# A change to a kernel

A Trainium2 kernel in raw Bass. Each change is traced through the code before it is run; then its result is given, and at the end why.

## The inputs

From the reference program:

~~~python
kernel_name = 'mk_macaron_d1_jaxref_r8_aa1f4d'
~~~

The reference program's inputs, by name, type and shape:

~~~text
L0_attn_x: float32 [4, 512, 256]
L0_attn_W_in: float32 [256, 256]
L0_attn_W_out: float32 [256, 256]
L0_attn_log_A: float32 [32, 8]
L0_attn_W_dt: float32 [32, 256]
L0_attn_b_dt: float32 [32]
L0_ffn_gate_w: float32 [16, 256]
L0_ffn_gate_b: float32 [16]
L0_ffn_w1_shared: float32 [256, 176]
L0_ffn_w2_shared: float32 [176, 256]
L0_ffn_w3_shared: float32 [256, 176]
L0_ffn_w1_routed: float32 [16, 256, 176]
L0_ffn_w2_routed: float32 [16, 176, 256]
L0_ffn_w3_routed: float32 [16, 256, 176]
~~~

## The kernel

This version passes the check below. Parts that the changes do not touch are left out, as marked.

~~~python
import concourse.bass as bass
from concourse import mybir
from contextlib import ExitStack
import numpy as np
B, T, D = 4, 512, 256
H = 176
NE, TOPK = 16, 4
HEADS = 32
P = 128
N = B * T
NT = N // P
DC = D // P
# ... lines 13 to 36 left out
SHARED_BEHIND = (0, 5, 13, 21, 32)
MEASURED = 7
SCALED = ((0, 4), (4, 8), (8, EARLY_TILES))
TABLE_AFTER = 76
SH_BEFORE, SH_ENDS, SH_LAST = 1, 12, NT
HID_AHEAD = 6
SUMS_AFTER = {12: (0, 1), 13: (2, 3), 14: (4, 5, 6, 7)}
CHAIN_HIGHS = {1: (6, 7, 8, 9), 5: (10,), 8: (11,)}
PICK_HIGHS = {0: 12, 2: 13, 4: 14, 6: 15}
LATE_AFTER = (6, 8, 10, 12)
ROUTED = ((0, NT - 3), (NT - 3, NT))
LAST_SILU = NT - 4
X_GROUPS = ((0, 4), (4, 8), (8, NT))
EPS = 1e-5
ROUND = float(2 ** 23 * P)
W13 = DC * 2 * H
W2C = 2 * D
WE = W13 + W2C
GS = 2 * H + NE
WSH = DC * GS + W2C
# ... lines 57 to 63 stand in the diff
MW = 3 * DC * D
UP_AGAIN = [sum(e >= MAMBA_E for e in u) for u in (DVE_UP, POOL_UP)]
SET_SIGMOID, SET_SQRT, SET_LN_EXP, SET_SILU = 2, 3, 6, 18
C_ID, C_TOK, C_IE, C_SEG, C_ONE, C_GB, C_MB = 0, 128, 144, 160, 176, 177, 193
NCST = C_MB + 4
H_TRI, H_ONE, H_I4 = 0, 128, 256
H_EV = H_I4 + TOPK * P
NHCST = H_EV + 2
def build(nc, x_d, w13r_d, w2r_d, w13s_d, w2s_d, wm_d, cst_d, hcst_d, out_d):
    f32, f32r, f16, i32, u32 = (mybir.dt.float32, mybir.dt.float32r, mybir.dt.float16,
                                mybir.dt.int32, mybir.dt.uint32)
    ALU = mybir.AluOpType
    ACT = mybir.ActivationFunctionType
    AX = mybir.AxisListType
    ds = bass.ds
    ctx = ExitStack()
    with ctx:
        def sb(name, shape, dt=f32):
            return ctx.enter_context(nc.sbuf_tensor(name, shape, dt))
        def sem(name):
# ... lines 84 to 89 left out
        w_routed = sb("w_routed", [P, NE, 2, WE], f32r)
        w_shared = sb("w_shared", [P, 2, WSH], f32r)
# ... lines 92 to 95 left out
        stage = [sb("stage0", [P, WSH]), sb("stage1", [P, WE])]
        xres = sb("xres", [P, NT, D])
        r_base = -(-nc.sbuf_base // 32) * 32
        ring_r = sb("ring_r", [P, 2048], f32r)
        raw_ring = nc.alloc_sbuf_tensor_at("raw_ring", [P, 2048], f32, offset=r_base)
        ring_f = sb("ring_f", [P, 2048])
        ring_x = sb("ring_x", [P, 1024], f32r)
        xT = [[ring[:, (b * 2 + h) * 256:(b * 2 + h + 1) * 256] for h in range(2)] for ring in (ring_r, ring_x) for b in range(2)]
        hT = [[ring_r[:, 1024 + (b * 2 + h) * 256:1024 + (b * 2 + h + 1) * 256] for h in range(2)] for b in range(2)]
        ring_g = sb("ring_g", [P, (XG - UN) * D])
        xg = [ring_f[:, k * D:(k + 1) * D] for k in range(UN)] + [ring_g[:, k * D:(k + 1) * D] for k in range(XG - UN)]
        hid = [ring_f[:, 1024 + b * 2 * P:1024 + (b + 1) * 2 * P] for b in range(2)]
        up = [stage[1][:, 512 + b * H:512 + (b + 1) * H] for b in range(2)]
        yb = [ring_f[:, 1536 + b * D:1536 + (b + 1) * D] for b in range(2)]
        ring_h = ring_f[:, :].bitcast(f16)
        oh = ring_h[:, 2048:3072].rearrange("p (t k e) -> p t k e", t=NT, k=TOPK)
        prod = ring_f[:, 0:1024].rearrange("p (t k e) -> p t k e", t=NT, k=TOPK)
# ... lines 113 to 116 left out
                          [picks[b].rearrange("p (s k) -> p s k", k=TOPK) for b in (0, 2, 4)])
        pickB, pickS = ([picks[b].rearrange("p (k s) -> p k s", k=TOPK) for b in (h, h + 2, 4 + h)] for h in range(2))
        cst = sb("cst", [P, NCST])
        hcst = sb("hcst", [P, NHCST], f16)
        ident = cst[:, C_ID:C_ID + P]
        w2_shared = raw_shared[0:HC, 1, DC * GS:WSH]
        i4 = hcst[:, H_I4:H_EV].rearrange("p (s k) -> p s k", k=TOPK)
        hTe = [raw_ring[0:HC, b * 256:(b + 1) * 256] for b in range(3)]
        sh_out = [raw_ring[:, 768 + b * D:768 + (b + 1) * D] for b in range(4)]
        hTs = [raw_ring[0:HC, b * 512:(b + 1) * 512] for b in range(4)]
        lg = sb("lg", [P, NT, NE])
        lg_room = lg[:, :, :].rearrange("p t e -> p (t e)")
        stats = lg_room[:, 0:NT * 6].rearrange("p (t s) -> p t s", s=6)
        mv = lg_room[:, NT * 6:NT * 8].rearrange("p (t s) -> p t s", s=2)
        veps = lg_room[:, NT * 8:NT * 9]
        ntmp = lg_room[:, NT * 9:NT * 10]
        rstd = sb("rstd", [P, NT])
        nmr = sb("nmr", [P, NT])
        rt = [stage[0], stage[1]]
        si = sb("si", [P, NT * TOPK], i32)
# ... lines 137 to 142 stand in the diff
        r1 = lambda a, b: rt[1][:, a:b]
        te = r0(1104, 1104 + NT_TE)[0:1, :].bitcast(i32)
        lohi = r0(1040, 1104).bitcast(f16)
        v8 = r0(0, 128).rearrange("p (t k) -> p t k", k=8)
        i8 = r0(128, 256).bitcast(u32).rearrange("p (t k) -> p t k", k=8)
        wsum = r0(320, 336)
        rawlg = r1(0, 256)
        by_expert = lambda a: a.rearrange("p (e t) -> p e t", e=NE)
        in_order = lambda a: a.rearrange("p (e t) -> p t e", e=NE)
        by_block = lambda a: a.rearrange("p (t e) -> p t e", e=NE)
        segments, rank = r1(0, 256), r1(0, 256)
        step_up, taken = ring_f[:, 0:256], ring_f[:, 0:256]
        whole_pad = ring_f[:, 0:NE * (NT + 1)].rearrange("p (e t) -> p e t", e=NE)
        counted, nth, waiting = ring_f[:, 272:528], ring_f[:, 272:528], ring_f[:, 0:256]
        current = ring_f[:, 528:528 + NE * NT + 1]
        teq = r1(1128, 1128 + NT_TE).bitcast(f16).rearrange("p (h s) -> p h s", h=2)
        m_w = [stage[0][:, 0:512], stage[0][:, 512:1024], stage[1][:, 0:512]]
        m_xT = [mroom[:, b * 512:(b + 1) * 512] for b in range(2)]
        m_xp = mroom[:, 1024:1536]
        m_xn = [mroom[:, 1536 + b * 512:2048 + b * 512].rearrange("p (t d) -> p t d", t=MT) for b in range(2)]
        m_y = [mroom[:, 2560 + b * 512:3072 + b * 512] for b in range(2)]
        early_rows = [r1(0, D), r1(D, 2 * D), r1(864, 864 + D), lg_room[:, 0:D],
                      raw_shared[:, 0, DC * GS:DC * GS + D], raw_shared[:, 0, DC * GS + D:WSH]]
        cg = [mroom[:, 3584 + b * TOPK * D:3584 + (b + 1) * TOPK * D].rearrange("p (k d) -> p k d", k=TOPK) for b in range(LATE)]
        shared_rows = [r0(b * D, (b + 1) * D) for b in range(4)]
        early_stats = r1(1120, 1192).rearrange("p (t s) -> p t s", s=6)
        early_mv = r1(1192, 1216).rearrange("p (t s) -> p t s", s=2)
        early_veps, early_tmp = hid_room[:, 512:512 + EARLY_TILES], hid_room[:, 528:528 + EARLY_TILES]
        cgl = [mroom[:, b * TOPK * D:(b + 1) * TOPK * D].rearrange("p (k d) -> p k d", k=TOPK) for b in range(LATE)]
        hidb = [r0(b * H, (b + 1) * H) for b in range(HID_AHEAD)]
        hidb += [mroom[:, 8 * TOPK * D + b * H:8 * TOPK * D + (b + 1) * H] for b in range(8)]
        xT4 = [[ring_r[:, (b * 2 + h) * 256:(b * 2 + h + 1) * 256] for h in range(2)] for b in range(4)]
        late = [w_routed[:, g, 0, :].bitcast(f32) for g in range(MAMBA_E, NE)]
        xn = [[late[(t // 4 + 2 * f) % 4][:, t % 4 * D:(t % 4 + 1) * D] for t in range(NT)] for f in range(2)]
        hidk = ([r1(256, 256 + H)] + [r1(512 + b * H, 512 + (b + 1) * H) for b in range(3)]
                + [r0(336 + b * H, 336 + (b + 1) * H) for b in range(4)]
                + [raw_shared[:, 0, DC * GS + b * H:DC * GS + (b + 1) * H] for b in range(2)]
# ... lines 180 to 186 stand in the diff
        q_xT, q_xp, q_z, q_y = [pb[3], pb[0]], [pb[4], pb[5], pb[2]], [pb[6], pb[1]], pb[7]
        p_xT, p_h, p_hT, p_y = pb[0:2], pb[2:4], pb[4:6], pb[6:8]
        p_xA, p_hA = pb[0:2] + pb[6:8], pb[2:6]
        p_slot = pb[1][:, 0:256]
        p_if4, p_rw = pb[1][:, 0:64], pb[1][:, 64:80]
        p_first, p_base = pb[1][:, 0:256], pb[1][:, 0:256]
        p_up, p_mine, p_diag = pb[1][:, 256:512], pb[1][:, 256:512], pb[1][:, 256:512]
        p_past, p_begun = pb[0][:, 0:NT * NE], pb[0][:, NT * NE:2 * NT * NE]
        p_new, p_place, p_place_tile = p_begun, pb[0][:, 256:258], pb[0][:, 258:260]
        p_sig = [pb[0][:, 0:ROUTED[0][1] * NE], pb[1][:, 128:128 + (NT - ROUTED[1][0]) * NE]]
        p_slotf, p_si, p_loi, p_hii = (pb[0][:, k * 64:(k + 1) * 64] for k in range(4))
        p_si, p_loi, p_hii = p_si.bitcast(i32), p_loi.bitcast(i32), p_hii.bitcast(i32)
        p_lohi = pb[0][:, 128:256].bitcast(i32)
        p_pre, p_tot, p_tok, p_te = (pb[0][:, 0:NT * NE], pb[0][:, NT * NE:2 * NT * NE], pb[1][:, 0:NS],
                                     pb[1][0:1, 128:128 + NT_TE])
        s_cst = sem("constants_loaded")
        s_hcst = sem("half_constants_loaded")
        s_x = [sem(f"x_loaded{i}") for i in range(4)]
        s_wsh = sem("shared_up_loaded")
# ... lines 206 to 246 left out
        s_yw = [sem(f"y_written{b}") for b in range(2)]
        s_sig = sem("sigmoid_ready")
        s_mem = sem("members_ready")
        s_cum = sem("counts_ready")
        s_pk = sem("picks_ready")
        s_pkb = sem("pick_tiles_ready")
        s_pka = sem("pick_slots_ready")
        s_pkd = sem("picks_used")
        s_te = sem("tile_ends_ready")
        s_ted = sem("tile_experts_summed")
        s_rt = sem("tile_experts_ready")
        s_ti = sem("token_indices_ready")
        s_cg = [sem(f"late_rows_gathered{b}") for b in range(LATE_WHOLE)]
        s_ct = [[sem(f"last_rows_gathered{b}_{q}") for q in range(TOPK)] for b in range(LATE - LATE_WHOLE)]
        s_sf = sem("shared_added_first")
        s_cd = sem("combined")
        s_er = [sem(f"early_row_fetched{r}") for r in range(ROWS)]
        s_ea = sem("early_added")
        s_wo = sem("mamba_out_loaded")
        s_dv = sem("dve_chain")
# ... lines 267 to 273 stand in the diff
            return e - NHD + 1 if f == 0 else NE - NHD + e - MAMBA_E + 1
        def combined_before(f, t):
            return TOPK * (f * LATE + max(0, t - EARLY_TILES))
        def combined_to(f, t):
            pair = t // 2
            if tile_by_tile(f, pair):
                return combined_before(f, t + 1)
            return combined_before(f, 2 * pair) + 2 * (TOPK - 1) + t % 2 + 1
        def gathered(f, t, q):
            i = t - EARLY_TILES
            return (s_cg[i], 16 * TOPK * (f + 1)) if i < LATE_WHOLE else (s_ct[i - LATE_WHOLE][q], 16 * (f + 1))
        def scaled(c):
            early = EARLY_TILES // MT
            return c // 2 + 1 if c < early else c - early + 1 + len(SCALED)
        def tiles_before(t):
            return min(NS, 4 * (t + 1) + NE - 1)
        def written(f, b, n):
            return 16 * (f * tiles_of(b, 2) + (n - b + 1) // 2)
        def early_after(n):
            return max(4 * (n // TOPK) + EARLY_FIRST, EARLY_FIRST + 7 * n // 5)
# ... lines 294 to 308 left out
        def part(c, q, u=None):
            w = P * len(tiles(c))
            return slice(q * w, (q + 1) * w) if u is None else slice(q * w + u * P, q * w + (u + 1) * P)
        def whole(c):
            return slice(0, DC * P * len(tiles(c)))
        def at_end(stage, g):
            return lambda c: stage(g) if c == NMC - 1 else None
        def staggered(stages):
            for s in range(NMC + M_LAG):
                for lag, stage_of in stages:
                    if 0 <= s - lag < NMC:
                        stage_of(s - lag)
# ... lines 321 to 339 left out
        def _(sp):
            x_v = x_d.rearrange("(t p) d -> p t d", p=P)
            for q in range(4):
                sp.dma_start(xres[:, 4 * q:4 * q + 4, :], x_v[:, 4 * q:4 * q + 4, :]).then_inc(s_x[q], 16)
                if q == 0:
                    sp.dma_start(cst[:, :], cst_d).then_inc(s_cst, 16)
                    sp.dma_start(raw_shared[:, 1, 0:DC * GS], w13s_d).then_inc(s_wsh, 16)
            sp.dma_start(w2_shared, w2s_d).then_inc(s_wsd, 16)
            sp.dma_start(hcst[:, :], hcst_d).then_inc(s_hcst, 16)
            def load_experts(g):
                e = slice(2 * g, 2 * g + 2)
                sp.dma_start(raw_routed[g][:, :, 1, 0:W13], w13r_d[e].rearrange("e p c -> p e c")).then_inc(s_we[g], 16)
                sp.dma_start(raw_routed[g][:, :, 1, W13:WE], w2r_d[e].rearrange("e p c -> p e c")
                             ).then_inc(s_we[g], 16)
            def load_late(e):
                lo = raw_routed[e // 2][:, e % 2, 1, :]
                sp.dma_start(lo[:, 0:W13], w13r_d[e]).then_inc(s_wf[e - MAMBA_E], 16)
                sp.dma_start(lo[:, W13:WE], w2r_d[e]).then_inc(s_wf[e - MAMBA_E], 16)
            def xn_out(f, t):
                sp.wait_ge(s_xn, f * NT + t + 1)
                sp.dma_start(xn_dram[t * P:(t + 1) * P, :], xn[f][t]).then_inc(s_xw[t // 4], 16)
            def y_out(f, i, c):
                j = i * UN + c
                sp.wait_ge(s_yo, f * NS + j + 1)
                sp.dma_start(ys_dram[ds(j * P, P), :], yb[c % 2]).then_inc(s_yw[c % 2], 16)
            def hid_out(f, t):
                sp.wait_ge(s_m, f * STEPS + t + 1)
                sp.dma_start(hid_dram[t * P:(t + 1) * P, :], hidk[t]).then_inc(s_hw[t // 4], 16)
            def shared_out(t):
                sp.wait_ge(s_eo, t + 1)
                sp.dma_start(sh_dram[t * P:(t + 1) * P, :], sh_out[t % 4]).then_inc(s_sw[t % 4], 16)
            def shared_in(t):
                if t >= 4:
                    sp.wait_ge(s_sf, t - 3)
                sp.dma_start(shared_rows[t % 4], sh_dram[t * P:(t + 1) * P, :]).then_inc(s_cs[t % 4], 16)
            def hid_in(t):
                if t >= len(hidb):
                    sp.wait_ge(s_st, (t - len(hidb)) // 2 + 1)
                sp.dma_start(hidb[t % len(hidb)], hid_dram[t * P:(t + 1) * P, :]).then_inc(s_hl[t // 2], 16)
            for g in range(MAMBA_E // 2):
                load_experts(g)
            for f in range(2):
                if f == 1:
                    sp.wait_ge(m_s["res"], NMC)
# ... lines 384 to 397 left out
                if f == 1:
                    for g in range(NG):
                        sp.wait_ge(s_hw[g], group(0))
                    sp.wait_ge(s_rt, 2)
                    for t in range(HID_AHEAD):
                        hid_in(t)
                else:
                    sp.wait_ge(s_et, NT)
                    sp.wait_ge(s_rt, 1)
                    for b in range(4):
                        sp.wait_ge(s_sw[b], 16 * (NT // 4))
# ... lines 409 to 413 left out
                    sp.wait_ge(s_sf, NT)
                    sp.dma_start(stage[0][:, 0:1024], wm_d[:, 0:1024]).then_inc(s_wm, 16)
                with sp.Fori(1 if f else SHARED_BEHIND[-1] // UN, NS // UN) as i:
# ... lines 417 to 420 left out
                if f == 0:
                    sp.wait_ge(s_ea, EARLY)
                    sp.dma_start(stage[1][:, 0:512], wm_d[:, 1024:MW]).then_inc(s_wo, 16)
# ... lines 424 to 426 left out
            for t in range(NT):
                sp.wait_ge(s_sa, t // 2 + 1)
                if t >= EARLY_TILES:
                    sp.wait_ge(s_cd, combined_to(1, t))
                sp.dma_start(o_v[:, t:t + 1, :], xres[:, t:t + 1, :]).then_inc(s_out, 16)
            sp.wait_ge(s_out, 16 * NT)
        @block.gpsimd
        def _(pool):
# ... lines 435 to 445 left out
            def norm(f, t):
# ... lines 447 to 449 left out
                if f == 1:
# ... lines 451 to 453 left out
                    if t == NT // 2:
                        pool.wait_ge(m_s["res"], NMC)
                pool.tensor_scalar(xn[f][t], xres[:, t, :], rstd[:, t:t + 1], nmr[:, t:t + 1], ALU.mult, ALU.add
# ... lines 457 to 463 left out
            def fetch_early(f, n):
                t, q = divmod(n, TOPK)
                if q == 0:
                    for b in range(2):
                        pool.wait_ge(s_yw[b], written(f, b, tiles_before(t)))
                if n >= ROWS:
                    pool.wait_ge(s_ea, f * EARLY + n - ROWS + 1)
                pool.indirect_dma_start(early_rows[n % ROWS], None, ys_dram[0:tiles_before(t) * P, :],
                                        bass.IndirectOffsetOnAxis(ap=si[:, n:n + 1], axis=0)
                                        ).then_inc(s_er[n % ROWS], 16)
            def combine(f, t):
                for b in range(2):
                    pool.wait_ge(s_yw[b], written(f, b, tiles_before(t)))
                for q in range(TOPK):
                    n = t * TOPK + q
                    room = (cgl if f else cg)[t - EARLY_TILES]
                    pool.indirect_dma_start(room[:, q, :], None, ys_dram[0:tiles_before(t) * P, :],
                                            bass.IndirectOffsetOnAxis(ap=si[:, n:n + 1], axis=0)
                                            ).then_inc(gathered(f, t, q)[0], 16)
# ... lines 483 to 488 stand in the diff
                last.then_inc(m_s["xn"], 1)
            for f in range(2):
                for t in range(NT):
                    norm(f, t)
                for e in range(0 if f == 0 else MAMBA_E, NE):
                    low_expert(f, e)
                pool.wait_ge(s_ti, f + 1)
                for g in range(NG):
                    pool.wait_ge(s_xw[g], group(f))
                for j in range(NS):
                    gather(f, j)
                    for n in range(EARLY):
                        if early_after(n) == j:
                            fetch_early(f, n)
                for n in range(EARLY):
                    if n >= IN_LOOP:
                        fetch_early(f, n)
                pool.wait_ge(s_y, (f + 1) * NS)
                for t in range(EARLY_TILES, NT):
                    combine(f, t)
                for c in range(NMC - POOL_CHUNKS if f == 0 else NMC, NMC):
                    normalise(c)
        @block.scalar
        def _(act):
# ... lines 513 to 515 left out
            def high_up(f, e):
# ... lines 517 to 523 left out
                act.activation(w_routed[:, e, 0, 0:W13], raw_routed[e // 2][:, e % 2, 1, 0:W13], ACT.Copy)
            def high_down(e):
                act.activation(w_routed[:, e, 0, W13:WE], raw_routed[e // 2][:, e % 2, 1, W13:WE], ACT.Copy
# ... lines 527 to 533 left out
            def act_x(base):
                def stage(i, c):
                    n, b = base + i * UN + c, c % 2
                    act.wait_ge(s_xt, n + 1)
                    act.activation(xT[c % 4][0], p_xT[b][:, 0:DC * P], ACT.Copy).then_inc(s_xhi, 1)
                return stage
            def act_ht(f):
                def stage(i, c):
# ... lines 542 to 545 left out
                    act.activation(hT[b][0], p_hT[b][:, 0:2 * P], ACT.Copy).then_inc(s_hhi, 1)
                return stage
            def act_first(f, base):
                def stage(i, c):
                    n, b = i * UN + c, c % 2
                    act.wait_ge(s_h, base + n + 1)
                    act.activation(up[b], p_h[b][:, H:2 * H], ACT.Copy).then_inc(s_a, 1)
                return stage
            def act_slot_out(f):
                def stage(i, c):
                    b = c % 2
                    act.wait_ge(s_y, f * NS + i * UN + c + 1)
                    if not (isinstance(i, int) and i * UN + c < 2):
                        act.wait_ge(s_yw[b], 16 * (f * tiles_of(b, 2) + i * (UN // 2) + c // 2))
                    act.activation(yb[b], p_y[b][:, 0:D], ACT.Copy).then_inc(s_yo, 1)
                return stage
            def early_root(g):
# ... lines 563 to 566 left out
                act.activation(rstd[:, tt], rstd[:, tt], ACT.Exp, scale=-0.5).then_inc(m_s["r0"], 1)
# ... lines 568 to 578 left out
            def xs_high(f, t):
# ... lines 580 to 582 left out
                act.activation(xT4[t % 4][0], p_xA[t % 4][:, 0:DC * P], ACT.Copy).then_inc(s_xhi, 1)
# ... lines 584 to 586 left out
            def logits(f, t):
                act.wait_ge(s_h, f * STEPS + t + 1)
                act.activation(rawlg[:, t * NE:(t + 1) * NE], p_hA[t % 4][:, 2 * H:GS], ACT.Copy).then_inc(s_lg, 1)
# ... lines 590 to 593 left out
            def copy_early(n):
# ... lines 595 to 597 left out
                act.activation(hTe[n % 3], turned(n)[0:HC, 0:2 * P], ACT.Copy).then_inc(s_eh, 1)
            def evict_early(t):
# ... lines 600 to 602 left out
                act.activation(sh_out[t % 4], p_yE[t % 2][:, 0:D], ACT.Copy, scale=0.5).then_inc(s_eo, 1)
# ... lines 604 to 608 left out
            def copy_hidden(pair):
# ... lines 610 to 612 left out
                act.activation(hTs[pair % 4], p_hS[pair % 2][0:HC, :], ACT.Copy).then_inc(s_hs, 1)
            def scale_pick(f, t):
# ... lines 615 to 618 left out
                act.activation(pickS[t % 3], slots, ACT.Copy, scale=cst[:, C_TOK + t:C_TOK + t + 1]
                               ).then_inc(s_pk, 1)
            table(SET_SQRT)
            for f in range(2):
                base = f * STEPS
                for t in range(NT):
                    if f == 0 and t == 0:
                        deviation(0, slice(0, 4))
                        act.wait_ge(s_wsh, 16)
                        act.activation(w_shared[:, 0, 0:DC * GS], raw_shared[:, 1, 0:DC * GS], ACT.Copy
# ... lines 629 to 633 left out
                    if f == 1 and t == 2:
                        next_root(1)
# ... lines 636 to 665 left out
                    for n in steps_in_picks(t) if f == 0 else ():
                        shared_step(n)
                if f == 0:
                    for n in range(SH_LAST, NT + 1):
                        shared_step(n)
                    evict_early(NT - 1)
                base += NT
                if f == 1:
                    for g in range(NG):
                        act.wait_ge(s_hw[g], group(0))
                else:
                    for b in range(4):
                        act.wait_ge(s_sw[b], 16 * (NT // 4))
                pipeline(act, NS, [(LAG_H + 1, act_first(f, base)), (LAG_T + 1, act_ht(f)), (LAG_X, act_x(base)),
                                   (LAG_H + 1, act_silu(base)), (LAG_Y + 1, act_slot_out(f)), (LAG_Y + 1, act_roots(f))],
                         looped=EARLY_FIRST)
                for pair in range(NT // 2 if f else 0):
                    copy_hidden(pair)
                if f == 0:
# ... lines 685 to 691 stand in the diff
                        if c < EARLY_TILES // MT:
                            return
                        tt = slice(*CHUNKS[c])
                        act.wait_ge(m_s["var"], scaled(c))
                        act.activation(rstd[:, tt], veps[:, tt], ACT.Ln).then_inc(m_s["ln"], 1)
                        act.wait_ge(m_s["ln"], scaled(c))
                        act.activation(rstd[:, tt], rstd[:, tt], ACT.Exp, scale=-0.5).then_inc(m_s["r0"], 1)
                    def next_root(g):
                        tt = slice(*NEXT[g])
                        act.wait_ge(m_s["var2"], g + 1)
                        act.activation(rstd[:, tt], veps[:, tt], ACT.Ln).then_inc(m_s["ln2"], 1)
                        act.wait_ge(m_s["ln2"], g + 1)
                        act.activation(rstd[:, tt], rstd[:, tt], ACT.Exp, scale=-0.5).then_inc(m_s["r02"], 1)
                    def normalise(c):
                        if c >= NMC - POOL_CHUNKS:
                            return
                        act.wait_ge(m_s["scale"], scaled(c))
                        if c >= 2:
                            act.wait_ge(m_s["xt"], c - 1)
                        for q, t in enumerate(tiles(c)):
                            last = act.activation(m_xn[c % 2][:, q, :], xres[:, t, :], ACT.Identity,
                                                  bias=nmr[:, t:t + 1], scale=rstd[:, t:t + 1])
                        last.then_inc(m_s["xn"], 1)
                    def x_in(c):
                        act.wait_ge(m_s["xt"], c + 1)
                        if c >= 2:
                            act.wait_ge(m_s["xp"], c - 1)
                        act.activation(m_xT[c % 2][:, whole(c)], q_xT[c % 2][:, whole(c)], ACT.Copy).then_inc(m_s["xin"], 1)
                    def xp_in(c):
                        act.wait_ge(m_s["xp"], c + 1)
                        if c >= 1:
                            act.wait_ge(m_s["z"], c)
                        act.activation(m_xp[:, whole(c)], q_xp[c % 3][:, whole(c)], ACT.Copy).then_inc(m_s["xps"], 1)
# ... lines 725 to 739 stand in the diff
                        act.activation(m_t[b][:, whole(c)], m_t[b][:, whole(c)], ACT.Exp, scale=-1.0).then_inc(m_s["exp"], 1)
# ... lines 741 to 753 stand in the diff
            def link(ins):
                chain[0] += 1
                ins.then_inc(s_dv, 1)
                dve.wait_ge(s_dv, chain[0])
            def mark(ins):
                chain[0] += 1
                ins.then_inc(s_dv, 1)
                return chain[0]
            def statistics(t):
                return dve.bn_stats(stats[:, t, :], xres[:, t, :])
            def variances(first, end):
                for t in range(first, end):
                    last = dve.bn_aggr(mv[:, t, :], stats[:, t, :])
                link(last)
                dve.tensor_scalar(rstd[:, first:end], mv[:, first:end, 1], EPS, None, ALU.add).then_inc(s_ln, 1)
            def scales(n, first, end):
                tt = slice(first, end)
                dve.wait_ge(s_sd, n + 1)
                link(dve.reciprocal(rstd[:, tt], rstd[:, tt]))
                dve.scalar_tensor_tensor(nmr[:, tt], mv[:, tt, 0], -1.0, rstd[:, tt], ALU.mult, ALU.mult
                                         ).then_inc(s_nm, 1)
            def dve_x(base):
                def stage(i, c):
                    b = c % 4
                    dve.wait_ge(s_xhi, base + i * UN + c + 1)
                    dve.tensor_tensor(xT[b][1], p_xT[c % 2][:, 0:DC * P], xT[b][0].bitcast(f32),
# ... lines 780 to 796 left out
            def xs_low(f, t):
                dve.wait_ge(s_xhi, f * STEPS + t + 1)
                dve.tensor_tensor(xT4[t % 4][1], p_xA[t % 4][:, 0:DC * P], xT4[t % 4][0].bitcast(f32), ALU.subtract
# ... lines 800 to 816 left out
            def route_members(f):
# ... lines 818 to 820 left out
                for n, (first, end) in enumerate(ROUTED):
                    dve.wait_ge(s_sig, 2 * f + n + 1)
                    link(dve.tensor_tensor(lg[:, first:end, :], p_sig[n].rearrange("p (t e) -> p t e", e=NE),
                                           cst[:, C_GB:C_GB + NE].unsqueeze(1).broadcast_to((P, end - first, NE)), ALU.add))
# ... lines 825 to 831 left out
                ie = cst[:, C_IE:C_IE + NE]
# ... lines 833 to 837 left out
            def route_weights(f):
                v4 = v8[:, :, 0:TOPK]
                link(dve.tensor_reduce(wsum, v4, AX.X, ALU.add))
# ... lines 841 to 843 left out
            def route_slots(f):
                ones = cst[:, C_ONE:C_ONE + 1].broadcast_to((P, NT * NE))
# ... lines 846 to 851 left out
                link(dve.tensor_tensor_scan(counted, segments, p_tot, 0.0, ALU.mult, ALU.add))
                dve.tensor_tensor(p_first, counted, p_tot, ALU.subtract)
                link(dve.tensor_scalar(p_up, counted, P / 2 - 0.5, ROUND, ALU.add, ALU.add))
# ... lines 855 to 858 left out
                link(dve.tensor_tensor_scan(nth, ones, p_begun, 0.0, ALU.mult, ALU.add))
                dve.tensor_scalar(by_expert(waiting), p_begun.rearrange("p (t e) -> p e t", e=NE), 0.0, None, ALU.is_equal)
                link(dve.tensor_tensor(by_block(p_past), by_block(p_pre), in_order(rank), ALU.add))
# ... lines 862 to 864 left out
                link(dve.tensor_tensor_scan(current[:, 1:NE * NT + 1], waiting, p_mine, 0.0, ALU.mult, ALU.add))
# ... lines 866 to 868 left out
                dve.tensor_tensor(by_block(p_base), by_block(p_past), last_tile, ALU.add)
                link(dve.tensor_tensor(by_block(step_up), by_block(p_new), last_tile, ALU.subtract))
                dve.tensor_reduce(p_place, p_diag.rearrange("p (h s) -> p h s", h=2), AX.X, ALU.add)
                link(dve.scalar_tensor_tensor(taken, p_past, 0.0, step_up, ALU.is_ge, ALU.mult))
                dve.tensor_scalar(p_place_tile, p_place, 1.0 / P, -1.0, ALU.mult, ALU.add)
                sl = p_slot.rearrange("p (t e) -> p t e", e=NE)
                link(dve.tensor_tensor(p_slot, p_base, taken, ALU.add))
# ... lines 876 to 878 left out
                link(dve.tensor_reduce(p_slotf, prod.rearrange("p t k e -> p (t k) e"), AX.X, ALU.add))
# ... lines 880 to 917 left out
            def row_added(f, n):
# ... lines 919 to 924 left out
                dve.scalar_tensor_tensor(xres[:, t, :], early_rows[r], wk[:, n:n + 1], xres[:, t, :],
                                         ALU.mult, ALU.add).then_inc(s_ea, 1)
# ... lines 927 to 929 left out
            def spread(g):
# ... lines 931 to 934 left out
                dve.tensor_scalar(early_veps[:, tt], early_mv[:, tt, 1], EPS, None, ALU.add).then_inc(m_s["var"], 1)
            def shared_rows_first(f):
                def stage(i, c):
# ... lines 938 to 942 left out
                    dve.tensor_tensor(xres[:, t, :], xres[:, t, :], shared_rows[b], ALU.add).then_inc(s_sf, 1)
# ... lines 944 to 953 left out
            def add(f, t, q, wait):
# ... lines 955 to 959 left out
                dve.scalar_tensor_tensor(xres[:, t, :], rows[:, q, :], wk[:, n:n + 1], xres[:, t, :],
                                         ALU.mult, ALU.add).then_inc(s_cd, 1)
            def combine_first(pair, halves):
                if tile_by_tile(0, pair):
                    for b in halves:
                        t = 2 * pair + b
                        for q in range(TOPK):
                            add(0, t, q, combined_before(0, t) + q if q else None)
                    return
                done = combined_before(0, 2 * pair)
                for q in range(TOPK):
                    for b in range(2):
                        add(0, 2 * pair + b, q, done + 2 * q + b - 1 if q else None)
            def shared_sum(pair):
# ... lines 974 to 977 left out
                dve.scalar_tensor_tensor(xp, p_yS[pair % 4][:, :], 0.5, xp, ALU.mult, ALU.add).then_inc(s_sa, 1)
            def combine_last(t):
                if t == NT - 1:
                    dve.wait_ge(s_sa, NT // 2)
                for q in range(TOPK):
                    add(1, t, q, combined_before(1, t) + q if q else None)
# ... lines 984 to 986 left out
            def newton_on(n, r, v, w, mean, shift, ready, count, done):
# ... lines 988 to 994 left out
                elif n == 2:
                    newton[0] = mark(dve.tensor_scalar(w, w, -0.5, 1.5, ALU.mult, ALU.add))
                elif n == 3:
                    newton[0] = mark(dve.tensor_tensor(r, r, w, ALU.mult))
                else:
                    dve.scalar_tensor_tensor(shift, mean, -1.0, r, ALU.mult, ALU.mult).then_inc(done, 1)
            def newton_step(n, tt, ready, count, done):
                newton_on(n, rstd[:, tt], veps[:, tt], ntmp[:, tt], mv[:, tt, 0], nmr[:, tt], ready, count, done)
            def early_newton(n, g):
                tt = slice(*SCALED[g])
                newton_on(n, rstd[:, tt], early_veps[:, tt], early_tmp[:, tt], early_mv[:, tt, 0], nmr[:, tt],
                          m_s["r0"], g + 1, m_s["scale"])
# ... lines 1007 to 1011 left out
            def shared_up():
                dve.wait_ge(s_shi, 1)
                up = slice(0, DC * GS)
                dve.tensor_tensor(w_shared[:, 1, up], raw_shared[:, 1, up], w_shared[:, 0, up].bitcast(f32),
                                  ALU.subtract).then_inc(s_slo, 1)
            for f in range(2):
# ... lines 1018 to 1069 left out
                else:
# ... lines 1071 to 1075 left out
                    def combined(c):
                        if c < EARLY_TILES // MT:
                            return
                        combine_first(tiles(c)[0] // 2, [t % 2 for t in tiles(c)])
                        dve.wait_ge(s_cd, combined_to(0, tiles(c)[-1]))
                        for t in tiles(c):
                            last = statistics(t)
                        link(last)
                        for t in tiles(c):
                            last = dve.bn_aggr(mv[:, t, :], stats[:, t, :])
                        link(last)
                        tt = slice(*CHUNKS[c])
                        dve.tensor_scalar(veps[:, tt], mv[:, tt, 1], EPS, None, ALU.add).then_inc(m_s["var"], 1)
                    def own_step(n):
                        def stage_of(c):
                            if c in (1, 3):
                                early_newton(n, c // 2 + 1)
                            if c >= EARLY_TILES // MT:
                                newton_step(n, slice(*CHUNKS[c]), m_s["r0"], scaled(c), m_s["scale"])
                        return stage_of
                    def next_step(n):
                        return lambda g: newton_step(n, slice(*NEXT[g]), m_s["r02"], g + 1, m_s["scale2"])
# ... lines 1098 to 1105 stand in the diff
                            dve.wait_ge(m_s["y"], c - 1)
                        if tiles(c)[0] * P % T:
                            dve.wait_ge(m_s["scan"], c)
                        for q in range(DC):
                            qs = part(c, q)
                            end = part(c - 1, q).stop if c else 1
                            first = m_y[(c - 1) % 2][:, end - 1:end]
                            last = dve.tensor_tensor_scan(m_y[c % 2][:, qs], m_t[c % 2][:, qs], q_xp[c % 3][:, qs],
                                                          first if tiles(c)[0] * P % T else 0.0, ALU.mult, ALU.add)
                        last.then_inc(m_s["scan"], 1)
                    def residual(c):
                        dve.wait_ge(m_s["y"], c + 1)
                        n = len(tiles(c))
                        xr = xres[:, slice(*CHUNKS[c]), :]
                        dve.tensor_tensor(xr, xr, q_y[:, 0:n * D].rearrange("p (t d) -> p t d", t=n), ALU.add
                                          ).then_inc(m_s["res"], 1)
                    def next_statistics(c):
                        dve.wait_ge(m_s["res"], c + 1)
                        for t in tiles(c):
                            last = statistics(t)
                        if c >= NMC - 3:
                            link(last)
                    def next_variances(g):
# ... lines 1129 to 1132 left out
                        dve.tensor_scalar(veps[:, tt], mv[:, tt, 1], EPS, None, ALU.add).then_inc(m_s["var2"], 1)
# ... lines 1134 to 1136 left out
                    staggered([(3, softplus), (1, own[0]), (4, residual), (1, own[1]), (1, own[2]), (1, own[3]),
                               (1, own[4]), (3, scan), (0, combined), (4, next_statistics),
                               (2, at_end(next_variances, 0)), (3, at_end(next_scales, 0)),
                               (4, at_end(next_variances, 1))])
        @block.tensor
        def _(pe):
# ... lines 1143 to 1154 left out
            def pe_x(f, base):
                def stage(i, c):
                    b, k = c % 2, c % XG
                    pe.wait_ge(s_g[k], 16 * (f * tiles_of(k, XG) + i * (PE_UN // XG) + c // XG + 1))
                    pe.wait_ge(s_xlo, base + i * PE_UN + c - 1)
                    for q in range(DC):
# ... lines 1161 to 1163 left out
            def pe_hidden(base):
                def stage(i, c):
# ... lines 1166 to 1171 left out
                    mm3(p_h[b][:, 0:2 * H], [(hi[:, q * P:(q + 1) * P], lo[:, q * P:(q + 1) * P],
                                              w(P, 0, q * 2 * H, 2 * H), w(P, 1, q * 2 * H, 2 * H)) for q in range(DC)]
# ... lines 1174 to 1201 left out
            def turn_x(f, t):
                pe.wait_ge(s_xn, f * NT + t + 1)
                if f == 1 and t == 3:
                    pe.wait_ge(m_s["res"], NMC)
                if t >= 4:
                    pe.wait_ge(s_xlo, f * STEPS + t - 3)
                for q in range(DC):
                    last = pe.transpose(p_xA[t % 4][:, q * P:(q + 1) * P], xn[f][t][:, q * P:(q + 1) * P], ident)
                last.then_inc(s_xt, 1)
            def hidden(f, t):
# ... lines 1212 to 1216 left out
                mm3(p_hA[b][:, 0:GS], [(xT4[b][0][:, q * P:(q + 1) * P], xT4[b][1][:, q * P:(q + 1) * P],
                                        w_shared[:, 0, q * GS:(q + 1) * GS], w_shared[:, 1, q * GS:(q + 1) * GS])
                                       for q in range(DC)]).then_inc(s_h, 1)
# ... lines 1220 to 1285 left out
            for f in range(2):
# ... lines 1287 to 1321 left out
                if f == 0:
                    pe.wait_ge(s_wm, 16)
                    def turn(c):
                        pe.wait_ge(m_s["xn"], c + 1)
                        if c >= 2:
                            pe.wait_ge(m_s["xin"], c - 1)
                        for q in range(DC):
                            for u in range(len(tiles(c))):
                                last = pe.transpose(q_xT[c % 2][:, part(c, q, u)],
                                                    m_xn[c % 2][:, u, q * P:(q + 1) * P], ident)
                        last.then_inc(m_s["xt"], 1)
                    def by_channel(c, out, m, src):
                        for e in range(DC):
                            for q in range(DC):
                                last = pe.matmul(out[:, part(c, e)],
                                                 m_w[m][:, q * D + e * P:q * D + (e + 1) * P],
                                                 src[:, part(c, q)], start=(q == 0), stop=(q == DC - 1))
                        return last
                    def inputs(c):
                        pe.wait_ge(m_s["xin"], c + 1)
                        if c >= 3:
                            pe.wait_ge(m_s["scan"], c - 2)
                        by_channel(c, q_xp[c % 3], 0, m_xT[c % 2]).then_inc(m_s["xp"], 1)
# ... lines 1345 to 1351 stand in the diff
                        if c == 0:
                            pe.wait_ge(s_wo, 16)
                        if c >= 1:
                            pe.wait_ge(m_s["res"], c)
                        for u in range(len(tiles(c))):
                            for q in range(DC):
                                last = pe.matmul(q_y[:, u * D:(u + 1) * D],
# ... lines 1359 to 1365 stand in the diff
    c[:, C_TOK:C_TOK + NT] = np.arange(NT)[None, :] * P + np.arange(P)[:, None]
    c[:, C_IE:C_IE + NE] = np.arange(NE)
    c[:, C_SEG + 1:C_SEG + NT] = 1.0
    c[:, C_ONE] = 1.0
    h = np.zeros((P, NHCST), np.float16)
    h[:, H_TRI:H_TRI + P] = np.triu(np.ones((P, P)), 1)
    h[:, H_ONE:H_ONE + P] = 1.0
    h[:, H_I4:H_EV] = np.repeat(np.arange(P), TOPK)
    h[:, H_EV:] = np.arange(2 * P).reshape(2, P).T // NT
    return c, h
def kernel(**inputs):
    import concourse.bacc as bacc
    from concourse.bass_utils import run_bass_kernel_spmd
    a = {k: np.asarray(v) for k, v in inputs.items()}
    w13 = np.concatenate([a["L0_ffn_w1_routed"], a["L0_ffn_w3_routed"]], axis=2)
    w13r = np.ascontiguousarray(w13.reshape(NE, DC, P, 2 * H).transpose(0, 2, 1, 3)).reshape(NE, P, W13)
    w2r = np.zeros((NE, P, 2, D), np.float32)
    w2r[:, :, 0] = a["L0_ffn_w2_routed"][:, 0:P]
    w2r[:, 0:HB, 1] = w2r[:, 64:64 + HB, 1] = a["L0_ffn_w2_routed"][:, P:H]
    w2r = w2r.reshape(NE, P, W2C)
    w13s = np.concatenate([a["L0_ffn_w1_shared"], a["L0_ffn_w3_shared"], a["L0_ffn_gate_w"].T], axis=1)
    w13s = np.ascontiguousarray(w13s.reshape(DC, P, GS).transpose(1, 0, 2)).reshape(P, DC * GS)
# ... lines 1388 to 1390 left out
    wm = np.concatenate([w.reshape(DC, P, D).transpose(1, 0, 2).reshape(P, DC * D) for w in wm], axis=1)
    cst, hcst = _constants()
    cst[:, C_GB:C_GB + NE] = a["L0_ffn_gate_b"][None, :]
    cst[:, C_MB:C_MB + DC] = a["L0_attn_log_A"].reshape(DC, P).T
    cst[:, C_MB + DC:C_MB + 2 * DC] = np.repeat(a["L0_attn_b_dt"], hd).reshape(DC, P).T
    arrays = {
        "x_in": a["L0_attn_x"].reshape(N, D), "w13r": w13r, "w2r": w2r, "w13s": w13s, "w2s": w2s,
        "wm": wm, "cst": cst, "hcst": hcst,
# ... lines 1399 to 1407 left out
~~~

## The check

Each version is built for the chip and then run in the instruction-level simulator with its race detector on. The run must end, and the outputs must be finite and agree with the reference within bounds. A version can fail by a data race, a semaphore race, a deadlock, NaN or inf, wrong values, a read of memory that it has not written, or a refusal by the build. The simulator fills memory that was never written with NaN and refuses most reads of bytes that still belong to an earlier tile.

## Change 1, to the kernel above

~~~diff
--- before.py
+++ after.py
@@ -57,7 +57,7 @@
 MT = 2
 CHUNKS = [(t, t + MT) for t in range(0, NT - MT, MT)] + [(t, t + 1) for t in range(NT - MT, NT)]
 NMC = len(CHUNKS)
-POOL_CHUNKS = 3
+POOL_CHUNKS = 6
 NEXT = [(0, NT - MT), (NT - MT, NT)]
 M_LAG = 4
 MAMBA_E = 12
@@ -137,6 +137,8 @@
         wk = sb("wk", [P, NT * TOPK])
         tokidx = sb("tokidx", [P, NS], i32)
         nega = sb("nega", [P, DC])
+        negb = sb("negb", [P, DC])
+        shift = sb("shift", [P, DC])
         hid_room = sb("hid_room", [P, 4 * H])
         hid += [hid_room[:, b * 2 * P:(b + 1) * 2 * P] for b in range(2)]
         r0 = lambda a, b: rt[0][:, a:b]
@@ -180,7 +182,6 @@
                 + [hid_room[:, b * H:(b + 1) * H] for b in range(4)]
                 + [ring_f[:, 1536 + b * H:1536 + (b + 1) * H] for b in range(2)])
         m_t = [ring_f[:, b * 512:(b + 1) * 512] for b in range(2)]
-        m_r = [ring_f[:, 1024 + b * 512:1024 + (b + 1) * 512] for b in range(2)]
         pb = [ctx.enter_context(nc.psum_tensor(f"bank{i}", [P, 512], f32)) for i in range(8)]
         p_hS, p_yS = [pb[0], pb[3]], [pb[1], pb[2], pb[4], pb[5]]
         p_hE, p_yE = [pb[4], pb[5], pb[7], pb[2]], [pb[6], pb[3]]
@@ -267,7 +268,7 @@
         s_fin = sem("layer_done")
         s_out = sem("out_written")
         m_s = {n: sem("m_" + n) for n in ("var2", "ln2", "r02", "scale2", "var", "ln", "r0", "scale", "xn", "xt", "xin", "xp", "xps", "z",
-                                          "abs", "relu", "exp", "log", "sp", "a", "scan", "y", "res", "neg")}
+                                          "abs", "exp", "log", "sp", "a", "scan", "y", "res", "neg")}
         def tiles_of(k, ring):
             return -(-(NS - k) // ring)
         def highs(f, e):
@@ -483,6 +484,8 @@
             def normalise(c):
                 pool.wait_ge(m_s["scale"], scaled(c))
                 pool.wait_ge(m_s["xt"], c - 1)
+                if c == NMC - POOL_CHUNKS:
+                    pool.wait_ge(m_s["xn"], c)
                 for q, t in enumerate(tiles(c)):
                     last = pool.tensor_scalar(m_xn[c % 2][:, q, :], xres[:, t, :], rstd[:, t:t + 1], nmr[:, t:t + 1],
                                               ALU.mult, ALU.add)
@@ -685,7 +688,11 @@
                     act.activation(nega[:, :], cst[:, C_MB:C_MB + DC], ACT.Exp).then_inc(m_s["neg"], 1)
                     act.wait_ge(m_s["neg"], 1)
                     act.activation(nega[:, :], nega[:, :], ACT.Copy, scale=-1.0).then_inc(m_s["neg"], 1)
+                    act.activation(negb[:, :], cst[:, C_MB + DC:C_MB + 2 * DC], ACT.Copy, scale=-1.0).then_inc(m_s["neg"], 1)
                     act.wait_ge(m_s["neg"], 2)
+                    for q in range(DC):
+                        act.activation(shift[:, q:q + 1], cst[:, C_MB + DC + q:C_MB + DC + q + 1], ACT.Copy,
+                                       scale=nega[:, q:q + 1]).then_inc(m_s["neg"], 1)
                     def root(c):
                         if c in (1, 3):
                             early_root(c // 2 + 1)
@@ -725,15 +732,11 @@
                     def logarithm(c):
                         b = c % 2
                         act.wait_ge(m_s["z"], c + 1)
-                        if c == 1:
-                            for k in range(2):
-                                act.wait_ge(s_yw[k], 16 * tiles_of(k, 2))
                         if c >= 2:
                             act.wait_ge(m_s["scan"], c - 1)
                         for q in range(DC):
                             qs = part(c, q)
                             bias = cst[:, C_MB + DC + q:C_MB + DC + q + 1]
-                            act.activation(m_r[b][:, qs], q_z[b][:, qs], ACT.Relu, bias=bias)
                             last = act.activation(m_t[b][:, qs], q_z[b][:, qs], ACT.Abs, bias=bias)
                         last.then_inc(m_s["abs"], 1)
                         act.wait_ge(m_s["abs"], c + 1)
@@ -741,13 +744,15 @@
                         act.wait_ge(m_s["exp"], c + 1)
                         act.activation(m_t[b][:, whole(c)], m_t[b][:, whole(c)], ACT.Ln, bias=1.0).then_inc(m_s["log"], 1)
                     def decay(c):
+                        if c == 0:
+                            act.wait_ge(m_s["neg"], 3 + DC)
                         act.wait_ge(m_s["sp"], c + 1)
                         for q in range(DC):
                             qs = part(c, q)
                             last = act.activation(m_t[c % 2][:, qs], m_t[c % 2][:, qs], ACT.Exp,
-                                                  scale=nega[:, q:q + 1])
+                                                  bias=shift[:, q:q + 1], scale=nega[:, q:q + 1])
                         last.then_inc(m_s["a"], 1)
-                    staggered([(3, at_end(next_root, 0)), (2, xp_in), (3, decay), (1, normalise), (1, x_in), (2, logarithm), (0, root)])
+                    staggered([(3, at_end(next_root, 0)), (3, decay), (2, xp_in), (1, normalise), (1, x_in), (2, logarithm), (0, root)])
         @block.vector
         def _(dve):
             chain = [0]
@@ -1098,8 +1103,14 @@
                     own = [own_step(n) for n in range(5)]
                     following = [next_step(n) for n in range(5)]
                     def softplus(c):
+                        if c == 0:
+                            dve.wait_ge(m_s["neg"], 3)
                         dve.wait_ge(m_s["log"], c + 1)
-                        dve.tensor_tensor(m_t[c % 2][:, whole(c)], m_t[c % 2][:, whole(c)], m_r[c % 2][:, whole(c)], ALU.add).then_inc(m_s["sp"], 1)
+                        for q in range(DC):
+                            qs = part(c, q)
+                            last = dve.scalar_tensor_tensor(m_t[c % 2][:, qs], q_z[c % 2][:, qs], negb[:, q:q + 1],
+                                                            m_t[c % 2][:, qs], ALU.max, ALU.add)
+                        last.then_inc(m_s["sp"], 1)
                     def scan(c):
                         dve.wait_ge(m_s["a"], c + 1)
                         if c >= 2:
@@ -1345,7 +1356,7 @@
                     def step_sizes(c):
                         pe.wait_ge(m_s["xps"], c + 1)
                         if c >= 2:
-                            pe.wait_ge(m_s["abs"], c - 1)
+                            pe.wait_ge(m_s["sp"], c - 1)
                         by_channel(c, q_z[c % 2], 1, m_xp).then_inc(m_s["z"], 1)
                     def outputs(c):
                         pe.wait_ge(m_s["scan"], c + 1)
@@ -1359,7 +1370,7 @@
                                                  m_y[c % 2][:, part(c, q, u)],
                                                  m_w[2][:, q * D:(q + 1) * D], start=(q == 0), stop=(q == DC - 1))
                         last.then_inc(m_s["y"], 1)
-                    staggered([(2, inputs), (2, step_sizes), (1, turn), (3, outputs)])
+                    staggered([(2, inputs), (1, turn), (2, step_sizes), (3, outputs)])
 def _constants():
     c = np.zeros((P, NCST), np.float32)
     c[:, C_ID:C_ID + P] = np.eye(P)
~~~

### Trace

1. The hunks in order.
- `POOL_CHUNKS` goes from 3 to 6.
- `negb` and `shift` are new `[P, DC]` f32 SBUF tensors.
- `m_r` (`ring_f` columns 1024:2048) goes.
- The semaphore `relu` goes.
- Pool `normalise` gains a wait on `xn`.
- Scalar fills `negb` and `shift`, each with an increment of `neg`.
- `logarithm` loses the Relu and the `s_yw` waits.
- `decay` gains a wait on `neg` and a bias.
- The Scalar stage order swaps `decay` and `xp_in`.
- `softplus` now reads `q_z` (pb[6], pb[1]) in PSUM.
- `step_sizes` waits on `sp` in place of `abs`.
- The PE stage order puts `turn` before `step_sizes`.

2. Chunks. N = 2048, so NT = 16. `CHUNKS` has seven pairs and two singles, so NMC = 9. Scalar now normalises c = 0..2 (`if c >= NMC - POOL_CHUNKS: return`) and Pool c = 3..8. Each chunk is done exactly once.

3. Can the two producers of `xn` meet the wrong wait? PE waits `m_s["xn"], c + 1`. Scalar gives increments 1..3. Pool at c = 3 first waits `m_s["xn"], c`, which is 3, so its increments are 4..9 in order. PE's wait for 4 can only be met by Pool's chunk 3. Pool's own wait for 3 comes before any increment of its own. Closed.

4. Pool's buffers. `m_xn[c % 2]` at c = 3 is `m_xn[1]`, last read by `turn(1)`; Pool waits `xt` ≥ 2, which is `turn(1)`. At c = 8 it waits `xt` ≥ 7, which is `turn(6)`. The value of EARLY_TILES is left out, but `SCALED` puts it above 8, so chunk 3 (tiles 6, 7) is early: `scaled(3)` = 2, the group (4, 8). Vector increments `scale` after the last Newton step, whose inputs passed through `r0`, so `rstd` and `nmr` are ready. Early row additions to `xres` lie before those statistics in Vector's stream. Chunk 3 has two tiles and only the last instruction increments. The Trainium skill's GPSIMD page says the cores do not wait for one another between instructions, but a core begins N+1 only after its share of N, and completion needs all eight, so the second completion covers the first. Closed.

5. Does Pool reach chunk 3 in time? It first runs `combine` for the late tiles, which waits only on `s_yw`, satisfied by SP output of expert rows, not by this phase. Its `normalise` needs `scale` (Vector), `xt` (PE) and the first three `xn` (Scalar). None of those needs later Pool work for c = 3. Closed.

6. Overwriting of what Pool reads. `residual(c)` writes `xres` after `y` ≥ c+1, reached from `xn` through turn, x_in, inputs, xp_in, step_sizes, logarithm, softplus, decay, scan and outputs. The chain covers Pool's read. `next_root(0)` overwrites `rstd[0:14]` after `var2`, placed at s = 10 after `residual(6)` at s = 10, so chunks 3..6 are already normalised. Closed.

7. Algebra. Before: t = Ln(1+exp(-|z+b|)) + relu(z+b), then exp(nega·t). Now Vector computes max(z, -b) + Ln(...), which is the softplus minus b. `decay` computes exp(nega·t' + shift) with `shift` = b·nega, restoring nega·b. `negb` comes from columns C_MB+DC+q with scale -1, the same columns as `bias`. The operand order (in0 op0 scalar) op1 in1 matches the other `scalar_tensor_tensor` calls. Same value up to rounding.

8. The count of `neg`. Exp gives 1, the negating Copy 2, `negb` 3, the two `shift` columns 4 and 5 (DC = 2). Could Scalar's wait for 2 be met by `negb` before `nega` is done? Both are in flight on Scalar. The Trainium skill's TensorE page calls the ACT queue strict FIFO, and the PSUM page repeats that; the update fires on completion of its own instruction. The second increment is therefore the `nega` Copy. `combine_first` also leaves a newer increment of one engine in flight behind its wait: for example q = 1, b = 0 waits `done + 1` after two adds. Vector waits 3 before reading `negb`, and `decay(0)` waits `3 + DC` = 5 before reading `shift`. Every byte has a writer before its first read.

9. Operand legality. `softplus` has one PSUM tensor input (`q_z`), one SBUF tensor (`m_t`) and a `[P, 1]` SBUF scalar, output in SBUF. The Trainium skill's PSUM page allows one PSUM tensor input for VectorE. In-place output has the same elements as in1. Copy with a pointer scale already appears in `scale_pick`; Identity with pointer bias and scale in `normalise`. Legal.

10. Banks of `q_z`. `abs(c)` on Scalar and `softplus(c)` on Vector both read bank c % 2; Vector waits `log` ≥ c+1, which follows `abs` through `exp`. PE's next write of the bank is `step_sizes(c+2)`, waiting `sp` ≥ c+1, thus after `softplus(c)`. For c = 2: `sp` ≥ 1. For c = 8: `sp` ≥ 7, chunk 6. The `sp` increment sits on the q = 1 instruction, with q = 0 ahead on the same queue. No collision on pb[6] or pb[1].

11. The removed `s_yw` waits guarded `m_r[1]`, which covered `yb` at 1536:2048. `m_t` takes only 0:1024, so no DMA source is touched. Does round f = 1 lean on them? `act_slot_out` skips its wait for the first two static slots. Pool's `combine(0, 15)` waits for `written(0, b, tiles_before(15))`; tiles_before(15) = min(NS, 79). NS is in an omitted line, but 64 member tiles plus 15 partial ones bound it at 79, so the wait covers all. The gather feeds `add`, statistics and `var`, which Scalar's `root` waits for. The same path covers `hidk` in that room. Closed by `act.wait_ge(m_s["var"], scaled(c))`.

12. Deadlock, middle trip s = 6.
- Vector: softplus(3) needs logarithm(3), Scalar s = 5; own(5) needs at most root(5), s = 5; residual(2) needs outputs(2), PE s = 5; scan(3) needs decay(3); then combined(6).
- Scalar: decay(3) needs softplus(3); xp_in(4) needs inputs(4) and `z` ≥ 4, step_sizes(3) at s = 5; normalise(5) is skipped; x_in(5) needs turn(5); logarithm(4) needs step_sizes(4) and scan(2); root(6) needs combined(6).
- PE: inputs(4) needs x_in(4), s = 5; turn(5) needs Pool's chunk 5, which at most needs own(5) and turn(3); step_sizes(4) needs xp_in(4) and softplus(2), s = 5; outputs(3) needs scan(3) and residual(2).
No edge returns. The new first place of `decay` needs only `softplus`, first on Vector.

13. First and last trips. At s = 1 PE `turn(0)` needs Scalar normalise(0), which has only skipped stages before it. At s = 2 Scalar xp_in(0) needs inputs(0), first on PE, while turn(1) needs normalise(1), behind xp_in(0) only. At s = 3 decay(0) needs softplus(0), fed by logarithm(0) at s = 2. At s = 10, step_sizes(8) needs `sp` ≥ 7, softplus(6) at s = 9. At s = 11, decay(8) follows softplus(8). `next_root(0)` at s = 11 waits `var2`, at s = 10 on Vector. All drain.

14. Remaining single buffers. `m_xp` is rewritten by xp_in(c) after `z` ≥ c; `m_t[c % 2]` by logarithm(c) after `scan` ≥ c-1; `q_xT` by turn(c) after `xin` ≥ c-1. The reorders alter none. The two tensors add 16 bytes of data per partition.

15. Weighing. No fault was found. The riskiest new access is Vector's PSUM read of `q_z` in `softplus`, closed by `pe.wait_ge(m_s["sp"], c - 1)`. Next is the shared `xn` count, closed by Pool's wait at c = 3, then the in-flight `neg` increments, closed by Scalar's FIFO order. The forecast is a pass.

Verdict before the run: it passes the check (chance of passing: 88 in 100).

### Result

The version passed the check. It also gave the right result on a Trainium2 chip.

## Why change 1 passed

A near version failed with a semaphore race:

~~~text
SemaphoreRace: PE (I-8613) waits for semaphore $226 m_xn >= 3, which can be met by Pool (I-1164) (incremented it to 3) and also by Activation (I-2910) (incremented it to 4): on hardware the wait may pass after either.
~~~

From that version to this one:

~~~diff
--- before.py
+++ after.py
@@ -485,4 +485,6 @@
                 pool.wait_ge(m_s["scale"], scaled(c))
                 pool.wait_ge(m_s["xt"], c - 1)
+                if c == NMC - POOL_CHUNKS:
+                    pool.wait_ge(m_s["xn"], c)
                 for q, t in enumerate(tiles(c)):
                     last = pool.tensor_scalar(m_xn[c % 2][:, q, :], xres[:, t, :], rstd[:, t:t + 1], nmr[:, t:t + 1],
~~~

`POOL_CHUNKS = 6` makes Scalar normalise chunks 0 to 2 and Pool chunks 3 to 8, all counted on `m_s["xn"]`. The place most easily broken is this handover. Chunk 3 is early: Pool waits for `scaled(3)` = 2 and for `m_s["xt"]` = 2, so `turn(1)` is done. Neither wait requires Scalar's `normalise(2)`: the second early scale group comes from `early_root` at chunk 1.

The added lines `if c == NMC - POOL_CHUNKS:` and `pool.wait_ge(m_s["xn"], c)` make Pool wait for 3 before it can give the fourth increment. PE's `pe.wait_ge(m_s["xn"], c + 1)` in `turn(2)` then means Scalar's chunk 2.

The near version lacks exactly these lines. Its message says that PE's wait for 3 can be met by Pool, whose increment took the count to 3, and also by Activation, whose increment took it to 4. PE could then transpose `m_xn[0]` before chunk 2 was written. The rule, one wait that unordered increments from two engines can meet, comes from the message.

With `POOL_CHUNKS = 3`, Pool began at chunk 6. The likely protection there was its late `scale`: `root(6)` stands behind `normalise(5)` in Scalar's order. That protection does not reach chunk 3.

The trace in hindsight. The forecast was right. Step 3 decided it: "Pool's own wait for 3 comes before any increment of its own" is exact, and the near version's message confirms the hazard it closes. Step 4's placing of the early row additions before the statistics, and step 12's claim that Pool's chunk 5 "needs own(5)", rest on left-out lines, the value of `EARLY_TILES` among them. The simulator pass settles, for that run, the doubts on `neg` counts, the `q_z` banks, deadlock and values; the separate chip run only shows a right result there.

To carry over. When the point at which a second engine takes over a shared counting semaphore moves earlier, check that its first increment still waits for the last increment of the first engine, since an ordering that came from a later scale or root may no longer apply.
